# Startup loads moved to one DMA queue, with the second input group loaded early; ScalarE order within a slot and two block-diagonal key slots changed

A Trainium2 kernel in raw Bass, reviewed for correctness before it was run.

## The reference

~~~python
import numpy as np
import jax
import jax.numpy as jnp
def _softmax(x, axis=-1):
    return jax.nn.softmax(x, axis=axis)
def _gelu(x):
    return jax.nn.gelu(x, approximate=True)
def _silu(x):
    return jax.nn.silu(x)
def _sigmoid(x):
    return jax.nn.sigmoid(x)
def _layernorm(x, axis=-1, eps=1e-05):
    m = jnp.mean(x, axis=axis, keepdims=True)
    v = jnp.var(x, axis=axis, keepdims=True)
    return (x - m) / jnp.sqrt(v + eps)
def _scatter_add(tgt, idx, src, axis=0):
    return tgt.at[idx].add(src)
def _segment_sum(src, seg, n):
    return jax.ops.segment_sum(src, seg, n)
kernel_name = 'mk_decoder_postln_d1_seqx_r8_53f84c'
def setup_inputs(seed: int=0):
    np.random.seed(seed)
    _w = jnp.asarray
    def _rec_inputs():
        import jax
        import jax.numpy as jnp
        _rk = jax.random.key(seed)
        x = -0.0003929 + 0.9999 * jax.random.normal(jax.random.fold_in(_rk, 1), (32, 128, 128), jnp.float32)
        _lenS = 128 - jax.random.randint(jax.random.fold_in(_rk, 7), (32,), 0, max(1, 128 // 4) + 1, jnp.int32)
        _lenS2 = 128 - jax.random.randint(jax.random.fold_in(_rk, 8), (32,), 0, max(1, 128 // 4) + 1, jnp.int32)
        _ctx_512P = jax.random.normal(jax.random.fold_in(_rk, 11), (32, 16, 64), jnp.float32)
        _ctx_512c = jax.random.dirichlet(jax.random.fold_in(_rk, 511), 0.3 * jnp.ones((16,), jnp.float32), (32, 128))
        _ctx_512t = jnp.einsum('bsk,bkd->bsd', _ctx_512c, _ctx_512P)
        _ctx_512t = _ctx_512t * jax.lax.rsqrt(jnp.mean(jnp.square(_ctx_512t)) + 1e-12) * 0.953939
        ctx_512 = -1.39393e-06 + 0.999914 * (_ctx_512t + 0.3 * jax.random.normal(jax.random.fold_in(_rk, 611), (32, 128, 64), jnp.float32))
        return (x, ctx_512)
    x, ctx_512 = _rec_inputs()
    def _L0_attn_setup():
        import jax, jax.numpy as jnp
        import numpy as np
        DIM_IN, DIM_OUT, DIM_INNER = (128, 128, 64)
        key = jax.random.key(seed)
        k1, k2, k3, k4 = jax.random.split(key, 4)
        x = jax.random.normal(k1, (4, 256, DIM_IN), dtype=jnp.float32)
        w_qkv = jax.random.uniform(k2, (DIM_INNER * 3, DIM_IN), dtype=jnp.float32, minval=-1.0, maxval=1.0) / np.sqrt(DIM_IN)
        w_out = jax.random.uniform(k3, (DIM_OUT, DIM_INNER), dtype=jnp.float32, minval=-1.0, maxval=1.0) / np.sqrt(DIM_INNER)
        b_out = jax.random.uniform(k4, (DIM_OUT,), dtype=jnp.float32, minval=-1.0, maxval=1.0) / np.sqrt(DIM_INNER)
        return {'x': x, 'w_qkv': w_qkv, 'w_out': w_out, 'b_out': b_out}
    _L0_attn_all = _L0_attn_setup()
    _L0_attn_in = {k: v for k, v in _L0_attn_all.items() if k in ('w_qkv', 'w_out', 'b_out')}
    del _L0_attn_all
    def _L0_xattn_setup():
        import jax, jax.numpy as jnp
        import numpy as np
        HEADS = 16
        D_MODEL = 128
        IMG_MODEL = 64
        D_K = D_MODEL // HEADS
        key = jax.random.key(seed)
        ks = jax.random.split(key, 12)
        B, LQ, LKV = (8, 256, 128)
        s_dm = 1.0 / np.sqrt(D_MODEL)
        s_im = 1.0 / np.sqrt(IMG_MODEL)
        return {'q': jax.random.normal(ks[0], (B, LQ, D_MODEL), jnp.float32), 'k': jax.random.normal(ks[1], (B, LKV, IMG_MODEL), jnp.float32), 'v': jax.random.normal(ks[2], (B, LKV, IMG_MODEL), jnp.float32), 'Wq': jax.random.normal(ks[3], (D_MODEL, D_MODEL), jnp.float32) * s_dm, 'bq': jnp.zeros((D_MODEL,), jnp.float32), 'Wk': jax.random.normal(ks[4], (IMG_MODEL, D_MODEL), jnp.float32) * s_im, 'bk': jnp.zeros((D_MODEL,), jnp.float32), 'Wv': jax.random.normal(ks[5], (IMG_MODEL, D_MODEL), jnp.float32) * s_im, 'bv': jnp.zeros((D_MODEL,), jnp.float32), 'Wo': jax.random.normal(ks[6], (D_MODEL, D_MODEL), jnp.float32) * s_dm, 'bo': jnp.zeros((D_MODEL,), jnp.float32)}
    _L0_xattn_all = _L0_xattn_setup()
    _L0_xattn_in = {k: v for k, v in _L0_xattn_all.items() if k in ('Wq', 'bq', 'Wk', 'bk', 'Wv', 'bv', 'Wo', 'bo')}
    del _L0_xattn_all
    def _L0_ffn_setup():
        import jax, jax.numpy as jnp
        import numpy as np
        QMAX = 127.0
        def _ste_round(v):
            return v + jax.lax.stop_gradient(jnp.round(v) - v)
        def _act_fake_quant(x, clip_factor):
            scale = jax.nn.sigmoid(clip_factor) * jnp.max(jnp.abs(x)) / QMAX
            return jnp.clip(_ste_round(x / scale), -QMAX - 1.0, QMAX) * scale
        def _weight_fake_quant(w):
            scale = jnp.max(jnp.abs(w), axis=1, keepdims=True) / QMAX
            return jnp.clip(_ste_round(w / scale), -QMAX - 1.0, QMAX) * scale
        key = jax.random.key(seed)
        k1, k2, k3, k4 = jax.random.split(key, 4)
        B, S, H, I = (8, 1024, 128, 352)
        return {'x': jax.random.normal(k1, (B, S, H), dtype=jnp.float32), 'clip_x': jnp.full((1,), 4.0, dtype=jnp.float32), 'clip_down': jnp.full((1,), 4.0, dtype=jnp.float32), 'w_gate': jax.random.normal(k2, (I, H), dtype=jnp.float32) * 0.02, 'w_up': jax.random.normal(k3, (I, H), dtype=jnp.float32) * 0.02, 'w_down': jax.random.normal(k4, (H, I), dtype=jnp.float32) * 0.02}
    _L0_ffn_all = _L0_ffn_setup()
    _L0_ffn_in = {k: v for k, v in _L0_ffn_all.items() if k in ('clip_x', 'clip_down', 'w_gate', 'w_up', 'w_down')}
    del _L0_ffn_all
    return {'x': x, 'ctx_512': ctx_512, 'L0_attn_w_qkv': _L0_attn_in['w_qkv'], 'L0_attn_w_out': _L0_attn_in['w_out'], 'L0_attn_b_out': _L0_attn_in['b_out'], 'L0_xattn_Wq': _L0_xattn_in['Wq'], 'L0_xattn_bq': _L0_xattn_in['bq'], 'L0_xattn_Wk': _L0_xattn_in['Wk'], 'L0_xattn_bk': _L0_xattn_in['bk'], 'L0_xattn_Wv': _L0_xattn_in['Wv'], 'L0_xattn_bv': _L0_xattn_in['bv'], 'L0_xattn_Wo': _L0_xattn_in['Wo'], 'L0_xattn_bo': _L0_xattn_in['bo'], 'L0_ffn_clip_x': _L0_ffn_in['clip_x'], 'L0_ffn_clip_down': _L0_ffn_in['clip_down'], 'L0_ffn_w_gate': _L0_ffn_in['w_gate'], 'L0_ffn_w_up': _L0_ffn_in['w_up'], 'L0_ffn_w_down': _L0_ffn_in['w_down']}
def reference(x, ctx_512, L0_attn_w_qkv, L0_attn_w_out, L0_attn_b_out, L0_xattn_Wq, L0_xattn_bq, L0_xattn_Wk, L0_xattn_bk, L0_xattn_Wv, L0_xattn_bv, L0_xattn_Wo, L0_xattn_bo, L0_ffn_clip_x, L0_ffn_clip_down, L0_ffn_w_gate, L0_ffn_w_up, L0_ffn_w_down):
    import jax
    import jax.numpy as jnp
    def _L0_attn_ref(x, w_qkv, w_out, b_out):
        import jax, jax.numpy as jnp
        import numpy as np
        DIM_IN, DIM_OUT, DIM_INNER = (128, 128, 64)
        scale = DIM_INNER ** (-0.5)
        qkv = jnp.einsum('bnd,ed->bne', x, w_qkv)
        q, k, v = jnp.split(qkv, 3, axis=-1)
        sim = jnp.einsum('bid,bjd->bij', q, k) * scale
        n = sim.shape[-1]
        causal = jnp.tril(jnp.ones((n, n), dtype=bool))
        sim = jnp.where(causal[None], sim, -jnp.finfo(sim.dtype).max)
        attn = jax.nn.softmax(sim, axis=-1)
        out = jnp.einsum('bij,bjd->bid', attn, v)
        return jnp.einsum('bnd,od->bno', out, w_out) + b_out
    def _L0_xattn_ref(q, k, v, Wq, bq, Wk, bk, Wv, bv, Wo, bo):
        import jax, jax.numpy as jnp
        import numpy as np
        HEADS = 16
        D_MODEL = 128
        IMG_MODEL = 64
        D_K = D_MODEL // HEADS
        B, LQ, _ = q.shape
        LKV = k.shape[1]
        qh = (q @ Wq + bq).reshape(B, LQ, HEADS, D_K).transpose(0, 2, 1, 3)
        kh = (k @ Wk + bk).reshape(B, LKV, HEADS, D_K).transpose(0, 2, 1, 3)
        vh = (v @ Wv + bv).reshape(B, LKV, HEADS, D_K).transpose(0, 2, 1, 3)
        scale = 1.0 / np.sqrt(D_K)
        scores = jnp.einsum('bhqd,bhkd->bhqk', qh, kh) * scale
        attn = jax.nn.softmax(scores, axis=-1)
        out = jnp.einsum('bhqk,bhkd->bhqd', attn, vh)
        concat = out.transpose(0, 2, 1, 3).reshape(B, LQ, D_MODEL)
        return concat @ Wo + bo
    def _L0_ffn_ref(x, clip_x, clip_down, w_gate, w_up, w_down):
        import jax, jax.numpy as jnp
        import numpy as np
        QMAX = 127.0
        def _ste_round(v):
            return v + jax.lax.stop_gradient(jnp.round(v) - v)
        def _act_fake_quant(x, clip_factor):
            scale = jax.nn.sigmoid(clip_factor) * jnp.max(jnp.abs(x)) / QMAX
            return jnp.clip(_ste_round(x / scale), -QMAX - 1.0, QMAX) * scale
        def _weight_fake_quant(w):
            scale = jnp.max(jnp.abs(w), axis=1, keepdims=True) / QMAX
            return jnp.clip(_ste_round(w / scale), -QMAX - 1.0, QMAX) * scale
        xq = _act_fake_quant(x, clip_x[0])
        gate = jnp.einsum('bsh,ih->bsi', xq, _weight_fake_quant(w_gate))
        up = jnp.einsum('bsh,ih->bsi', xq, _weight_fake_quant(w_up))
        h = _act_fake_quant(jax.nn.silu(gate) * up, clip_down[0])
        return jnp.einsum('bsi,hi->bsh', h, _weight_fake_quant(w_down))
    x = _layernorm(x + _L0_attn_ref(x, L0_attn_w_qkv, L0_attn_w_out, L0_attn_b_out), axis=-1)
    x = _layernorm(x + _L0_xattn_ref(x, ctx_512, ctx_512, L0_xattn_Wq, L0_xattn_bq, L0_xattn_Wk, L0_xattn_bk, L0_xattn_Wv, L0_xattn_bv, L0_xattn_Wo, L0_xattn_bo), axis=-1)
    x = _layernorm(x + _L0_ffn_ref(x, L0_ffn_clip_x, L0_ffn_clip_down, L0_ffn_w_gate, L0_ffn_w_up, L0_ffn_w_down), axis=-1)
    return x
_drawn_inputs = setup_inputs
def setup_inputs(seed=0):
    import zlib
    import numpy as np
    out = dict(_drawn_inputs(seed))
    spreads = {'L0_xattn_bq': (0.0, 0.345),
     'L0_xattn_bk': (0.0, 0.8),
     'L0_xattn_bv': (0.0, 0.1),
     'L0_xattn_bo': (0.0, 0.1)}
    factors = {'L0_ffn_w_gate': 5.699, 'L0_ffn_w_up': 5.582, 'L0_ffn_w_down': 5.626}
    for name, (base, spread) in spreads.items():
        noise = np.random.default_rng([zlib.crc32(name.encode()), seed]).standard_normal(out[name].shape)
        drawn = base * np.exp(spread * noise) if base else spread * noise
        out[name] = jnp.asarray(drawn.astype(out[name].dtype))
    for name, factor in factors.items():
        out[name] = (out[name] * factor).astype(out[name].dtype)
    return out
~~~

## The kernel before

This version passed the check below.

Parts that the change does not touch are left out, as marked.

~~~python
from contextlib import ExitStack
import concourse.bass as bass
from concourse import mybir
ALU = mybir.AluOpType
ACT = mybir.ActivationFunctionType
F32 = mybir.dt.float32
F16 = mybir.dt.float16
BF16 = mybir.dt.bfloat16
X = mybir.AxisListType.X
XY = mybir.AxisListType.XY
P = 128
SEQS = 32
B = 4
GROUPS = SEQS // B
N = B * P
INNER = 64
CTX = 64
HEADS = 16
D_K = 8
STRIPS = 4
HB = HEADS // STRIPS
BANKS = B * STRIPS
FF = 352
RC = 3
ROWS = [min(P, FF - P * r) for r in range(RC)]
EPS = 1e-5
QMAX = 127.0
MAGIC = 12582912.0
NEG = -3.0e38
MAX_HI = 256.0
SELF_SCALE = INNER ** -0.5
CROSS_SCALE = D_K ** -0.5
STACK = 3 * STRIPS * 16
PLACED = HB * 16
SLOTS = BANKS
LOAD_AT, XB_AT, XT_AT, XT_OUT_AT = 0, 0, 0, 1
QP_AT, QP_OUT_AT = 2, 3
SIM_AT, SIM_MAX_AT, PROBS_AT = 4, 5, 6
SPLIT_AT = 4
V1_AT, V1_OUT_AT = 6, 7
CT_AT, CT_OUT_AT = 8, 9
PT_AT, PT_OUT_AT = 9, 10
K_AT, K_HI_AT, K_LO_AT = 10, 11, 11
ATT_AT, Y1_AT, LN1_AT, X1_AT, X1B_AT = 11, (12, 13), 14, 16, 17
V_AT, V_OUT_AT = 13, 14
X1T_AT, X1T_OUT_AT = 17, 18
Q_AT, Q_HI_AT, Q_LO_AT = 19, 20, 21
KBD_AT = (19, 20, 24, 25)
Q2_AT = 27
P1_AT = 26
MAX_AT = P1_AT + 1
MSP_AT, MT_AT, MT_OUT_AT, PLACE_AT = (34, 42), (35, 43), (36, 44), 37
P2_AT = 42
PV_AT = P2_AT + 2
OTS_AT, OT_AT, NORM_AT = PV_AT + STRIPS, PV_AT + STRIPS + 1, PV_AT + STRIPS + 2
CNT_AT, CNT_OUT_AT = 71, 72
O_AT, Y2_AT, STATS2_AT, LN2_AT, AMAX_AT = 79, 80, 81, 82, 98
X2_AT = 92
AMAX_FROM = SLOTS * GROUPS + MAX_AT + 1
END = SLOTS * (GROUPS - 1) + AMAX_AT + 1
KBD_ZERO_AT = (5, 20, 30)
SIGMOID_AT = 33
FFN_WEIGHTS_AT = (8, 22)
KST_SET = 12
KCONST_SET, BV_SET, WOUT_SET, WQK_SET, WVO_SET = 6, 10, 7, 8, 9
WKV_SET, VX_SET, BO_SET = 14, 20, 21
SCALE_X, SCALE_H = 6, 11
def build(nc, x, ctx_in, w_qkv, w_out, b_out, wq, bq, wk, bk, wv, bv, wo, bo, clip_x, clip_down,
          w_gate, w_up, w_down, out):
    with ExitStack() as ctx:
        def sb(name, shape, dt=F32):
            return ctx.enter_context(nc.sbuf_tensor(name, shape, dt))
        def pb(name, shape):
            return ctx.enter_context(nc.psum_tensor(name, shape, F32))
        def sem(name):
            return ctx.enter_context(nc.semaphore(name))
        ident = sb("ident", [P, P])
        ident16 = sb("ident16", [P, P], F16)
        identb = sb("identb", [P, P], BF16)
        maskf = sb("maskf", [P, P])
        maskb = sb("maskb", [P, P], BF16)
        ones = sb("ones", [P, P])
        kcol = sb("kcol", [P, 2, 4])
        kconst = sb("kconst", [P, 1])
# ... lines 85 to 87 left out
        wout_t = sb("wout_t", [INNER, P])
        bout_b = sb("bout_b", [P, P])
        wq_sb = sb("wq_sb", [P, P])
        wk2 = sb("wk2", [P, P])
        wv2 = sb("wv2", [P, P])
        wo_sb = sb("wo_sb", [P, P])
        bo_b = sb("bo_b", [P, P])
        bq_c = sb("bq_c", [P, 1])
        bk_c = sb("bk_c", [P, 1])
        bv_c = sb("bv_c", [P, 1])
        clips = sb("clips", [1, 2])
        wgu = sb("wgu", [P, 2 * RC, P])
        wd_sb = sb("wd_sb", [P, FF])
        wqk = sb("wqk", [P, P])
        wvo = sb("wvo", [P, P])
# ... lines 103 to 118 left out
        xt = [sb(f"xt{i}", [P, B, P]) for i in range(2)]
        ct = [sb(f"ct{i}", [P, B, CTX]) for i in range(2)]
        cs = [sb(f"cs{i}", [P, B, 2, CTX], F16) for i in range(2)]
        xb = sb("xb", [P, B, P])
        x_t = sb("x_t", [P, N])
# ... lines 124 to 143 left out
        hid_flat = hid[:].rearrange("p c r n -> p (c r n)")
        kbd = [hid_flat[:, 8 * N * i:8 * N * (i + 1)].bitcast(F16).rearrange("p (g b j k) -> p g b j k", g=HB, b=B, j=STRIPS) for i in range(3)]
        q1 = [sb(f"q1_{i}", [P, HB, N], F16) for i in range(2)]
        q2 = [sb(f"q2_{i}", [P, HB, N], F16) for i in range(2)]
        kst = sb("kst", [P, HB, N], F16)
        vx_all = sb("vx_all", [P, 3, B, HEADS, 32])
        vx = [vx_all[:, i] for i in range(3)]
        mx = sb("mx", [P, B, HB, STRIPS])
        msp = sb("msp", [P, B, HEADS, 2], F16)
        m_t = sb("m_t", [2 * HEADS, N], F16)
        ex = [sb(f"ex{i}", [P, HB, P]) for i in range(4)]
        ots = [sb(f"ots{i}", [P, STRIPS, P]) for i in range(2)]
        rden = sb("rden", [P, STRIPS, HB])
        cn = [sb(f"cn{i}", [P, B, P]) for i in range(2)]
        cn_t = sb("cn_t", [P, N])
# ... lines 159 to 166 left out
        OT = pb("OT", [P, N])
        G = [pb(f"G{i}", [P, N]) for i in range(3)]
        w_first = sem("w_first")
        w_cross = sem("w_cross")
        w_ffn = sem("w_ffn")
        x_loaded = [sem(f"x_loaded{i}") for i in range(2)]
        c_loaded = [sem(f"c_loaded{i}") for i in range(2)]
# ... lines 174 to 291 left out
        GATE = [S1[:, 0, :], S1[:, 1, :], OT[:]]
        UP = [G[0][:], G[1][:], G[2][:]]
# ... lines 294 to 321 left out
        def ffn_weights_vector(dve):
            n = [0]
            def step(instruction):
                n[0] += 1
                instruction.then_inc(fw_step, 1)
                dve.wait_ge(fw_step, n[0])
            dve.wait_ge(w_ffn, 112)
            step(nc.vector.tensor_reduce(wgu_amax[:], wgu[:], X, ALU.max, apply_absolute_value=True))
            step(nc.vector.tensor_scalar(wgu_s[:], wgu_amax[:], 1.0 / QMAX, None, ALU.mult))
# ... lines 331 to 341 left out
        def ffn_weights_tensor(pe):
# ... lines 343 to 346 left out
            for r in range(RC):
                nc.tensor.transpose(OT[0:ROWS[r], P * r:P * r + P], wd_sb[:, P * r:P * r + ROWS[r]], ident[:])
            nc.tensor.matmul(OT[:, P * RC:P * RC + P], ones[:], wd_diag[:], start=True, stop=True).then_inc(fw_pe, 1)
        def ffn_weights_scalar(act):
            act.wait_ge(fw_pe, 1)
            nc.scalar.activation(wgu_t[:, 0:4, :], S2[:, 0, :].rearrange("p (c i) -> p c i", c=4), ACT.Copy, bias=-MAGIC).then_inc(fw_done, 1)
            nc.scalar.activation(wgu_t[:, 4:6, :], S2[:, 1, 0:2 * P].rearrange("p (c i) -> p c i", c=2), ACT.Copy, bias=-MAGIC).then_inc(fw_done, 1)
            nc.scalar.activation(wd_t[:, 0:2, :], OT[:, 0:2 * P].rearrange("p (c i) -> p c i", c=2), ACT.Copy, bias=-MAGIC).then_inc(fw_done, 1)
            nc.scalar.activation(wd_t[0:ROWS[2], 2, :], OT[0:ROWS[2], 2 * P:3 * P], ACT.Copy, bias=-MAGIC).then_inc(fw_done, 1)
            nc.scalar.activation(wds_b[:], OT[:, 3 * P:4 * P], ACT.Copy).then_inc(fw_done, 1)
            nc.scalar.activation(clip_e[:], clips[:], ACT.Exp, scale=-1.0).then_inc(fw_done, 1)
        def ffn_sync(sp):
            for c in range(GROUPS):
                sp.wait_ge(out_ready, B * (c + 1))
                sp.dma_start(out[B * c:B * c + B].rearrange("b s d -> s b d"), ob[c % 2]).then_inc(stored[c % 2], 16)
            for i in range(2):
                sp.wait_ge(stored[i], 16 * GROUPS // 2)
        def ffn_pool(pool):
            pool.wait_ge(x2_done, 2 * GROUPS)
            pool.wait_ge(x2h_done, 2 * GROUPS)
            pool.wait_ge(sc_step, SCALE_X)
            for c in range(GROUPS):
# ... lines 369 to 374 left out
                pool.wait_ge(up_done, c + 1)
                nc.gpsimd.tensor_tensor(hid[0:ROWS[2], c, 2, :], up[c % 2][0:ROWS[2], :], gate[n % 3][0:ROWS[2], :], ALU.mult).then_inc(h2_done, 1)
                pool.wait_ge(h2_done, c + 1)
                nc.gpsimd.memset(hid[ROWS[2]:P, c, 2, :], 0.0).then_inc(pool_set, 1)
                pool.wait_ge(pool_set, KST_SET + c + 1)
            def quantise_2(c):
# ... lines 381 to 397 left out
        def ffn_scalar(act):
# ... lines 399 to 402 left out
            for c in range(GROUPS):
                if c + 1 < GROUPS:
                    input_out(c + 1)
                for r in range(RC):
                    n, m = RC * c + r, ROWS[r]
                    act.wait_ge(pe_gu, n + 1)
                    if n == 0:
# ... lines 410 to 441 left out
        def ffn_tensor(pe):
# ... lines 443 to 458 left out
            for c in range(GROUPS):
# ... lines 460 to 462 left out
                for r in range(RC):
                    n, m = RC * c + r, ROWS[r]
                    up_to(pe, gate_done, n - 2, RC * GROUPS)
                    if c >= 1:
# ... lines 467 to 473 left out
            for c in range(GROUPS):
# ... lines 475 to 479 left out
                for b in range(B):
                    for r in range(RC):
                        last = nc.tensor.matmul(G[c % 2][:, P * b:P * b + P], hq[c % 2][0:ROWS[r], r, P * b:P * b + P], wd_t[0:ROWS[r], r, :],
                                                start=(r == 0), stop=(r == RC - 1))
                last.then_inc(pe_down, 1)
        def ffn_vector(dve):
# ... lines 486 to 511 left out
            for c in range(GROUPS):
# ... lines 513 to 519 left out
                if c >= 1:
                    dve.wait_ge(h2_done, c)
                    nc.vector.tensor_reduce(hmax[0:ROWS[2], 2 * c - 1:2 * c], hid[0:ROWS[2], c - 1, 2, :], X, ALU.max,
                                            apply_absolute_value=True).then_inc(hmax_done, 1)
                dve.wait_ge(h01_done, 2 * c + 2)
                nc.vector.tensor_reduce(hmax[:, 2 * c:2 * c + 1], hid[:, c, 0:2, :], XY, ALU.max,
                                        apply_absolute_value=True).then_inc(hmax_done, 1)
            dve.wait_ge(h2_done, GROUPS)
            nc.vector.tensor_reduce(hmax[0:ROWS[2], 2 * GROUPS - 1:2 * GROUPS], hid[0:ROWS[2], GROUPS - 1, 2, :], X, ALU.max,
                                    apply_absolute_value=True).then_inc(hmax_done, 1)
            dve.wait_ge(hmax_done, 2 * GROUPS)
# ... lines 531 to 535 left out
                dve.wait_ge(hb_done, c + 1)
                up_to(dve, pe_down, c - 1, GROUPS)
                nc.vector.tensor_scalar(hq[c % 2][:, 0:2, :], ha[c % 2][:, 0:2, :], -MAGIC, None, ALU.add).then_inc(hq_done, 1)
            quantise(0)
            for i in range(GROUPS + 1):
                if i < GROUPS:
                    c = i
                    dve.wait_ge(pe_down, c + 1)
                    up_to(dve, y3_done, c - 1, GROUPS)
                    nc.vector.tensor_tensor(z[c % 2], G[c % 2][:].rearrange("p (b d) -> p b d", b=B),
                                            wds_c[:].unsqueeze(1).broadcast_to([P, B, P]), ALU.mult).then_inc(z_done, 1)
                if i + 1 < GROUPS:
                    quantise(i + 1)
                if i >= 1:
                    c = i - 1
                    dve.wait_ge(y3_done, c + 1)
                    if c >= 1:
                        dve.wait_ge(ln3_step, 4 * c)
                    for b in range(B):
                        nc.vector.bn_stats(st3[:, b, :], y3[c % 4][:, b, :]).then_inc(st3_done, 1)
                    for b in range(B):
                        dve.wait_ge(st3_done, B * c + b + 1)
                        nc.vector.bn_aggr(mv3[:, b, :], st3[:, b, :]).then_inc(mv3_done, 1)
        block = ctx.enter_context(nc.Block())
        @block.sync
        def _(sp):
            def load_x(t):
                up_to(sp, pe_xt, t - 1, GROUPS)
                up_to(sp, xb_done, t - 1, GROUPS)
                sp.dma_start(xt[t % 2][:], x[B * t:B * t + B].rearrange("b s d -> s b d")).then_inc(x_loaded[t % 2], 16)
            def load_ctx(t):
                up_to(sp, cs_done, t - 1, GROUPS)
                sp.dma_start(ct[t % 2][:], ctx_in[B * t:B * t + B].rearrange("b s d -> s b d")).then_inc(c_loaded[t % 2], 16)
            load_x(0)
            sp.dma_start(wqkv_sb[:], w_qkv.rearrange("(a e) d -> e a d", a=3)).then_inc(w_first, 16)
            sp.dma_start(wout_sb[:], w_out).then_inc(w_first, 16)
            load_ctx(0)
            for slot in range(END):
                t = due(slot, LOAD_AT)
                if t is not None and t + 1 < GROUPS:
                    load_x(t + 1)
                    load_ctx(t + 1)
                t = due(slot, K_HI_AT)
                if t is not None:
                    sp.wait_ge(kh_done, t + 1)
                    up_to(sp, kbd_done, STRIPS * t, STRIPS * GROUPS)
                    if t == 0:
                        sp.wait_ge(pool_set, KST_SET)
                    for s, part in ((0, k_hi), (2, k_hi), (1, k_lo)):
                        if s == 2 and due(slot, K_HI_AT + 2 * SLOTS) is not None:
                            place_maxima(sp, t - 2, 1)
                        if s == 1:
                            sp.wait_ge(km_done, t + 1)
                        for g in range(HB):
                            sp.dma_start(kst[s:P:4, g, :], part[32 * g:32 * g + 32, :]).then_inc(k_stacked, 16)
                t = due(slot, K_HI_AT + 2 * SLOTS)
                if t is not None and t + 2 >= GROUPS:
                    place_maxima(sp, t, 1)
                t = due(slot, Q_HI_AT)
                if t is not None:
                    sp.wait_ge(qh_done, t + 1)
                    up_to(sp, s1_filled, BANKS * (t - 1), BANKS * GROUPS)
                    if t >= 2:
                        sp.wait_ge(q_copied[t % 2], 16 * (t // 2))
                    if t == 0:
                        sp.wait_ge(pool_set, KST_SET)
                    for s, part in enumerate((q_hi, q_hi, q_lo)):
                        if s == 2:
                            sp.wait_ge(qm_done, t + 1)
                        for g in range(HB):
                            sp.dma_start(q1[t % 2][s:P:4, g, :], part[32 * g:32 * g + 32, :]).then_inc(q_stacked[t % 2], 16)
                t = due(slot, Q2_AT)
                if t is not None:
                    sp.wait_ge(q_stacked[t % 2], STACK * (t // 2 + 1))
                    up_to(sp, s2_filled, BANKS * (t - 1), BANKS * GROUPS)
                    sp.dma_start(q2[t % 2][:], q1[t % 2][:]).then_inc(q_copied[t % 2], 16)
            ffn_sync(sp)
        @block.gpsimd
        def _(pool):
# ... lines 615 to 620 left out
            nc.gpsimd.affine_select(out=maskf[:], in_=maskf[:], compare_op=ALU.is_ge, fill=NEG, base=0,
                                    pattern=[[-1, P]], channel_multiplier=1).then_inc(pool_set, 1)
            for k, (row, fill) in enumerate(((3, MAX_HI), (19, 1.0))):
                nc.gpsimd.affine_select(out=kcol[:, k, :], in_=kcol[:, k, :], compare_op=ALU.not_equal, fill=fill,
                                        base=-row, pattern=[[-32, 4]], channel_multiplier=1).then_inc(pool_set, 1)
# ... lines 626 to 639 left out
            for slot in range(END):
                t = due(slot, XB_AT)
                if t is not None:
                    pool.wait_ge(x_loaded[t % 2], 16 * (t // 2 + 1))
                    if t == 0:
                        pool.wait_ge(w_first, 48)
                    up_to(pool, y1_done, B * t, B * GROUPS)
                    nc.gpsimd.tensor_tensor(xb[:], xt[t % 2][:], bout_b[:].unsqueeze(1).broadcast_to([P, B, P]), ALU.add).then_inc(xb_done, 1)
                if slot in KBD_ZERO_AT:
                    nc.gpsimd.memset(kbd[KBD_ZERO_AT.index(slot)], 0.0).then_inc(kbd_zero, 1)
                t = due(slot, X1B_AT)
                if t is not None:
                    pool.wait_ge(x1_done, 2 * (t + 1))
                    pool.wait_ge(x1h_done, 2 * (t + 1))
                    if t == 0:
                        pool.wait_ge(dve_set, BO_SET)
                    nc.gpsimd.tensor_tensor(xres[:, t], x1[:], bo_b[:].unsqueeze(1).broadcast_to([P, B, P]), ALU.add).then_inc(x1b_done, 1)
                t = due(slot, SPLIT_AT)
                if t is not None:
                    split_ctx(t)
                t = due(slot, PLACE_AT)
                if t is not None:
                    place_maxima(pool, t, 0)
                t = due(slot, LN1_AT)
                if t is not None:
                    pool.wait_ge(mv1_done, B * (t + 1))
                    up_to(pool, x1_done, 2 * t, 2 * GROUPS)
                    norm_factors(pool, ln1_step, 4 * t, mv1, ln1)
                    pool.wait_ge(ln1_step, 4 * t + 4)
                    up_to(pool, pe_x1t, t, GROUPS)
                    for b in (2, 3):
                        nc.gpsimd.tensor_scalar(x1[:, b, :], y1[:, b, :], ln1[:, 1, b:b + 1], ln1[:, 3, b:b + 1],
                                                ALU.mult, ALU.add).then_inc(x1h_done, 1)
                t = due(slot, LN2_AT)
                if t is not None:
                    pool.wait_ge(mv2_done, B * (t + 1))
                    up_to(pool, x2_done, 2 * t, 2 * GROUPS)
                    norm_factors(pool, ln2_step, 4 * t, mv2, ln2)
                    pool.wait_ge(ln2_step, 4 * t + 4)
                    for b in (2, 3):
                        nc.gpsimd.tensor_scalar(xres[:, t, b, :], y2[:, b, :], ln2[:, 1, b:b + 1], ln2[:, 3, b:b + 1],
                                                ALU.mult, ALU.add).then_inc(x2h_done, 1)
            ffn_pool(pool)
        @block.scalar
        def _(act):
            act.dma_start(bout_b[:], b_out.unsqueeze(0).broadcast_to([P, P])).then_inc(w_first, 16)
            act.dma_start(wk2[0:CTX, :], wk).then_inc(w_cross, 16)
            act.dma_start(wk2[CTX:P, :], wk).then_inc(w_cross, 16)
            act.dma_start(wv2[0:CTX, :], wv).then_inc(w_cross, 16)
            act.dma_start(wv2[CTX:P, :], wv).then_inc(w_cross, 16)
            act.dma_start(wq_sb[:], wq).then_inc(w_cross, 16)
            act.dma_start(wo_sb[:], wo).then_inc(w_cross, 16)
            act.dma_start(bq_c[:], bq.unsqueeze(1)).then_inc(w_cross, 16)
            act.dma_start(bk_c[:], bk.unsqueeze(1)).then_inc(w_cross, 16)
            act.dma_start(bv_c[:], bv.unsqueeze(1)).then_inc(w_cross, 16)
            act.dma_start(bo_b[:], bo.unsqueeze(0).broadcast_to([P, P])).then_inc(w_cross, 16)
            act.dma_start(clips[:, 0:1], clip_x.unsqueeze(0)).then_inc(w_ffn, 16)
            act.dma_start(clips[:, 1:2], clip_down.unsqueeze(0)).then_inc(w_ffn, 16)
            for k, w in enumerate((w_gate, w_up)):
                act.dma_start(wgu[:, RC * k:RC * k + 2, :], w[0:2 * P, :].rearrange("(r p) d -> p r d", p=P)).then_inc(w_ffn, 16)
                act.dma_start(wgu[0:ROWS[2], RC * k + 2, :], w[2 * P:FF, :]).then_inc(w_ffn, 16)
            act.dma_start(wd_sb[:], w_down).then_inc(w_ffn, 16)
            def copy_out(dst, src, done):
                nc.scalar.activation(dst, src, ACT.Copy).then_inc(done, 1)
            for slot in range(END):
                for b in range(B):
                    t = due(slot, OTS_AT + STRIPS * b)
                    if t is not None:
                        n = B * t + b
                        act.wait_ge(pv_done, STRIPS * (n + 1))
                        up_to(act, pe_ot, n - 1, B * GROUPS)
                        copy_out(ots[n % 2][:], OT[:], ot_done)
                t = due(slot, XT_OUT_AT)
                if t is not None:
                    act.wait_ge(pe_xt, t + 1)
                    up_to(act, pe_sim, t, GROUPS)
                    up_to(act, pe_v1, t, GROUPS)
                    copy_out(x_t[:], G[1][:], xt_done)
                t = due(slot, QP_OUT_AT)
                if t is not None:
                    act.wait_ge(pe_qp, t + 1)
                    copy_out(qp_t[:], G[1][:], qp_done)
                t = due(slot, V1_OUT_AT)
                if t is not None:
                    act.wait_ge(pe_v1, t + 1)
                    up_to(act, pe_att, t, GROUPS)
                    copy_out(v1[:], G[2][:], v1_done)
                t = due(slot, PROBS_AT)
                if t is not None:
                    act.wait_ge(sim_bias, t + 1)
                    for b in range(B):
                        nc.scalar.activation(probs[:, b, :], G[1][:, P * b:P * b + P], ACT.Exp, bias=nbias[:, b:b + 1],
                                             scale=SELF_SCALE, accum_out=rowsum[:, b:b + 1]).then_inc(p_done, 1)
                t = due(slot, CT_OUT_AT)
                if t is not None:
                    act.wait_ge(pe_ct, t + 1)
                    copy_out(c_t[:], G[2][:, 0:N // 2].bitcast(F16), ct_done)
                t = due(slot, PT_OUT_AT)
                if t is not None:
                    act.wait_ge(pe_pt, t + 1)
                    copy_out(probs_t[:], G[1][:], pt_done)
                t = due(slot, K_HI_AT)
                if t is not None:
                    act.wait_ge(pe_k, t + 1)
                    up_to(act, k_stacked, STACK * t, STACK * GROUPS)
                    nc.scalar.activation(k_hi[:], G[2][:], ACT.Identity, bias=bk_c[:, 0:1]).then_inc(kh_done, 1)
                t = due(slot, V_OUT_AT)
                if t is not None:
                    act.wait_ge(pe_v, t + 1)
                    if t == 0:
                        act.wait_ge(dve_set, VX_SET)
                    up_to(act, pv_done, BANKS * (t - 2), BANKS * GROUPS)
                    copy_out(vx[t % 3][:, :, :, 0:D_K], G[2][:].rearrange("p (b h d) -> p b h d", b=B, d=D_K), v_done)
                t = due(slot, X1_AT)
                if t is not None:
# ... lines 755 to 761 left out
                if t is not None:
                    act.wait_ge(pe_x1t, t + 1)
                    copy_out(x1_t[:], G[2][:], x1t_done)
                t = due(slot, Q_HI_AT)
                if t is not None:
                    act.wait_ge(pe_q, t + 1)
                    if t >= 1:
                        act.wait_ge(q_stacked[(t - 1) % 2], STACK * ((t - 1) // 2 + 1))
                    nc.scalar.activation(q_hi[:], G[2][:], ACT.Identity, bias=bq_c[:, 0:1]).then_inc(qh_done, 1)
                for half in range(2):
                    t = due(slot, MT_OUT_AT[half])
                    if t is not None:
                        act.wait_ge(pe_mt, 2 * t + half + 1)
                        if t >= 1:
                            act.wait_ge(m_placed[half], PLACED * t)
                        cols = slice(half * N // 2, (half + 1) * N // 2)
                        copy_out(m_t[:, cols], G[0][0:2 * HEADS, 0:N // 2].bitcast(F16)[:, cols], mt_done)
                t = due(slot, X2_AT)
                if t is not None:
                    act.wait_ge(ln2_step, 4 * (t + 1))
                    for b in (0, 1):
                        nc.scalar.activation(xres[:, t, b, :], y2[:, b, :], ACT.Identity, bias=ln2[:, 3, b:b + 1],
                                             scale=ln2[:, 1, b:b + 1]).then_inc(x2_done, 1)
                t = due(slot, CNT_OUT_AT)
                if t is not None:
                    act.wait_ge(pe_cnt, t + 1)
                    up_to(act, pe_o, t, GROUPS)
                    copy_out(cn_t[:], G[0][:], cnt_done)
                if slot == FFN_WEIGHTS_AT[1]:
                    ffn_weights_scalar(act)
                t, k = bank_due(slot, P2_AT)
                if t is not None:
                    n = BANKS * t + k
                    act.wait_ge(s2_filled, n + 1)
                    up_to(act, pv_done, n - 3, BANKS * GROUPS)
                    nc.scalar.activation(ex[n % 4][:], S2[:, n % 2, :], ACT.Exp, scale=CROSS_SCALE).then_inc(exp_done, 1)
            ffn_scalar(act)
        @block.tensor
        def _(pe):
            pe.wait_ge(w_first, 48)
            pe.wait_ge(pool_set, 8)
            nc.tensor.matmul(S1[:, 0, 0:P], wqkv_sb[:, 0, :], wqkv_sb[:, 1, :], start=True, stop=True).then_inc(pe_set, 1)
            nc.tensor.transpose(S1[0:INNER, 1, 0:P], wout_sb[:], ident[:]).then_inc(pe_set, 1)
            pe.wait_ge(dve_set, WOUT_SET)
            nc.tensor.matmul(S2[:, 0, 0:P], wqkv_sb[:, 2, :], wout_t[:], start=True, stop=True).then_inc(pe_set, 1)
            def transpose4(bank, src, done):
                for b in range(B):
                    last = nc.tensor.transpose(bank[:, P * b:P * b + P], src(b), ident[:])
                last.then_inc(done, 1)
            def product4(bank, lhs, rhs, done):
                for b in range(B):
                    last = nc.tensor.matmul(bank[:, P * b:P * b + P], lhs(b), rhs(b), start=True, stop=True)
                last.then_inc(done, 1)
            users = (
                [(OT_AT + STRIPS * b, norm_done, B, b + 1) for b in range(B)]
                + [(MT_AT[half], mt_done, 2, half + 1) for half in range(2)]
                + [(CNT_AT, cnt_done, 1, 1), (O_AT, y2_done, B, B)],
                [(XT_AT, xt_done, 1, 1), (QP_AT, qp_done, 1, 1), (SIM_AT, p_done, B, B), (PT_AT, pt_done, 1, 1), (ATT_AT, y1_done, B, B)],
                [(V1_AT, v1_done, 1, 1), (CT_AT, ct_done, 1, 1), (K_AT, km_done, 1, 1), (V_AT, v_done, 1, 1),
                 (X1T_AT, x1t_done, 1, 1), (Q_AT, qm_done, 1, 1)],
            )
            def bank_free(i, slot):
                before = [(at + SLOTS * min((slot - 1 - at) // SLOTS, GROUPS - 1), at, done, per, first)
                          for at, done, per, first in users[i] if at < slot]
                if before:
                    when, at, done, per, first = max(before, key=lambda user: user[0])
                    pe.wait_ge(done, per * ((when - at) // SLOTS) + first)
            for slot in range(END):
                t, k = bank_due(slot, P2_AT)
                if t is not None:
                    n = BANKS * t + k
                    b, j = k // STRIPS, k % STRIPS
                    if k % 8 == 0:
                        pe.wait_ge(m_placed[k // 8], PLACED * (t + 1))
# ... lines 836 to 843 left out
                if t is not None:
                    n = BANKS * t + k
                    b, g = k // HB, k % HB
                    if k == 0:
                        pe.wait_ge(kbd_done, STRIPS * (t + 1))
                        pe.wait_ge(q_stacked[t % 2], STACK * (t // 2 + 1))
                    up_to(pe, s1_read, n - 1, BANKS * GROUPS)
# ... lines 851 to 872 left out
                if t is not None:
                    pe.wait_ge(qp_done, t + 1)
                    nc.tensor.matmul(G[1][:], identb[:], maskb[:].unsqueeze(1).broadcast_to([P, B, P]), start=True, stop=False)
                    for b in range(B):
                        last = nc.tensor.matmul(G[1][:, P * b:P * b + P], qp_t[:, P * b:P * b + P], x_t[:, P * b:P * b + P],
# ... lines 878 to 917 left out
                if t is not None:
                    pe.wait_ge(x1t_done, t + 1)
                    if t == 0:
                        pe.wait_ge(w_cross, 160)
                    nc.tensor.matmul(G[2][:], wq_sb[:], x1_t[:], start=True, stop=True).then_inc(pe_q, 1)
                for b in range(B):
                    t = due(slot, OT_AT + STRIPS * b)
                    if t is not None:
                        pe.wait_ge(ot_done, B * t + b + 1)
                        bank_free(0, slot)
                        for j in range(STRIPS):
                            last = nc.tensor.transpose(G[0][:, P * j:P * j + P], ots[(B * t + b) % 2][:, j, :], ident[:])
                        last.then_inc(pe_ot, 1)
                for half in range(2):
                    t = due(slot, MT_AT[half])
# ... lines 933 to 945 left out
                if t is not None:
                    pe.wait_ge(cnt_done, t + 1)
                    bank_free(0, slot)
                    product4(G[0], lambda b: cn_t[:, P * b:P * b + P], lambda b: wo_sb[:], pe_o)
                if slot == QP_AT:
                    pe.wait_ge(w_cross, 160)
                    pe.wait_ge(dve_set, BV_SET)
                    nc.tensor.matmul(S2[:, 1, 0:P], bv_b[:], wo_sb[:], start=True, stop=True).then_inc(pe_set, 1)
                if slot == FFN_WEIGHTS_AT[1]:
                    ffn_weights_tensor(pe)
                t, last_k = bank_due(slot, PV_AT)
                if t is None or last_k % STRIPS == 0:
                    banks = ()
                else:
                    banks = (last_k - 1, last_k) if last_k % STRIPS == 1 else (last_k,)
                for k in banks:
                    n = BANKS * t + k
                    b, j = k // STRIPS, k % STRIPS
                    pe.wait_ge(exp_done, n + 1)
                    if j == 0:
                        up_to(pe, ot_done, B * t + b, B * GROUPS)
                    for g in range(HB):
                        last = nc.tensor.matmul(OT[32 * g:32 * g + 32, P * j:P * j + P], vx[t % 3][:, b, HB * g + j, :],
                                                ex[n % 4][:, g, :], start=True, stop=True)
                    last.then_inc(pv_done, 1)
            ffn_tensor(pe)
        @block.vector
        def _(dve):
# ... lines 974 to 977 left out
            nc.vector.memset(ones[:], 1.0).then_inc(dve_set, 1)
            nc.vector.memset(wgu[96:P, 2:2 * RC:RC, :], 1.0).then_inc(dve_set, 1)
            nc.vector.tensor_reduce(kconst[:], kcol[:], XY, ALU.add).then_inc(dve_set, 1)
            dve.wait_ge(pe_set, 2)
# ... lines 982 to 984 left out
            nc.vector.tensor_copy(wvo[:], S2[:, 0, 0:P]).then_inc(dve_set, 1)
            dve.wait_ge(w_cross, 160)
            dve.wait_ge(dve_set, 4)
            nc.vector.tensor_scalar(bv_b[:], ones[:], bv_c[:, 0:1], None, ALU.mult).then_inc(dve_set, 1)
            nc.vector.tensor_copy(wk_hi[:], wk2[:]).then_inc(dve_set, 1)
            nc.vector.tensor_copy(wv_hi[:], wv2[:]).then_inc(dve_set, 1)
            dve.wait_ge(dve_set, 12)
            nc.vector.tensor_tensor(wk_lo[:], wk2[:], wk_hi[:], ALU.subtract).then_inc(dve_set, 1)
            nc.vector.tensor_tensor(wv_lo[:], wv2[:], wv_hi[:], ALU.subtract).then_inc(dve_set, 1)
            for v in vx:
                nc.vector.memset(v[:, :, :, D_K + 1:32], 0.0).then_inc(dve_set, 1)
# ... lines 996 to 1003 left out
            for slot in range(END):
# ... lines 1005 to 1030 left out
                if t is not None:
                    dve.wait_ge(kh_done, t + 1)
                    up_to(dve, k_stacked, STACK * t, STACK * GROUPS)
                    nc.vector.scalar_tensor_tensor(k_lo[:], G[2][:], bk_c[:, 0:1], k_hi[:], ALU.add, ALU.subtract).then_inc(km_done, 1)
                for half in range(2):
                    t = due(slot, Y1_AT[half])
# ... lines 1037 to 1050 left out
                if t is not None:
                    dve.wait_ge(qh_done, t + 1)
                    if t >= 1:
                        dve.wait_ge(q_stacked[(t - 1) % 2], STACK * ((t - 1) // 2 + 1))
                    nc.vector.scalar_tensor_tensor(q_lo[:], G[2][:], bq_c[:, 0:1], q_hi[:], ALU.add, ALU.subtract).then_inc(qm_done, 1)
                for b in range(B):
                    t = due(slot, NORM_AT + STRIPS * b)
                    if t is not None:
                        n = B * t + b
                        ot = G[0][:].rearrange("p (j g e) -> p j g e", j=STRIPS, e=32)
                        dve.wait_ge(pe_ot, n + 1)
                        up_to(dve, norm_done, n, B * GROUPS)
                        nc.vector.reciprocal(rden[:], ot[:, :, :, D_K]).then_inc(rden_done, 1)
                        dve.wait_ge(rden_done, n + 1)
                        up_to(dve, pe_cnt, t - 1, GROUPS)
                        nc.vector.tensor_tensor(cn[t % 2][:, b, :].rearrange("p (g j d) -> p j g d", g=HB, j=STRIPS), ot[:, :, :, 0:D_K],
                                                rden[:].unsqueeze(3).broadcast_to([P, STRIPS, HB, D_K]), ALU.mult).then_inc(norm_done, 1)
                t = due(slot, Y2_AT)
                if t is not None:
# ... lines 1070 to 1101 left out
                if slot == 2:
                    dve.wait_ge(pe_set, 4)
                    nc.vector.tensor_tensor(bo_b[:], bo_b[:], S2[:, 1, 0:P], ALU.add).then_inc(dve_set, 1)
            ffn_vector(dve)
_INS = ["x", "ctx_512", "L0_attn_w_qkv", "L0_attn_w_out", "L0_attn_b_out", "L0_xattn_Wq", "L0_xattn_bq", "L0_xattn_Wk",
        "L0_xattn_bk", "L0_xattn_Wv", "L0_xattn_bv", "L0_xattn_Wo", "L0_xattn_bo", "L0_ffn_clip_x", "L0_ffn_clip_down",
        "L0_ffn_w_gate", "L0_ffn_w_up", "L0_ffn_w_down"]
def kernel(**inputs):
# ... lines 1110 to 1115 left out
    for name in _INS:
        a = _np.ascontiguousarray(inputs[name])
        arrays[f"in_{name}_dram"] = a
        args.append(nc.dram_tensor(f"in_{name}_dram", a.shape, _mybir.dt.from_np(a.dtype), kind="ExternalInput").ap())
    args.append(nc.dram_tensor("out_dram", (32, 128, 128), _mybir.dt.float32, kind="ExternalOutput").ap())
# ... lines 1121 to 1124 left out
~~~

## The change

The weight loads leave the ScalarE queue and are issued by the sync engine in order of first use, so that ScalarE starts its pipeline without first issuing eighteen DMAs. The second group of `x` and context is requested ahead of the feed-forward weights. In each ScalarE slot the copy of `OT` into `ots` now follows the other evacuations and the exponential, and the last two block-diagonal key builds run one slot earlier.

~~~diff
--- before.py
+++ after.py
@@ -44,9 +44,9 @@
 ATT_AT, Y1_AT, LN1_AT, X1_AT, X1B_AT = 11, (12, 13), 14, 16, 17
 V_AT, V_OUT_AT = 13, 14
 X1T_AT, X1T_OUT_AT = 17, 18
 Q_AT, Q_HI_AT, Q_LO_AT = 19, 20, 21
-KBD_AT = (19, 20, 24, 25)
+KBD_AT = (19, 20, 23, 24)
 Q2_AT = 27
 P1_AT = 26
 MAX_AT = P1_AT + 1
 MSP_AT, MT_AT, MT_OUT_AT, PLACE_AT = (34, 42), (35, 43), (36, 44), 37
@@ -568,12 +568,31 @@
                 sp.dma_start(ct[t % 2][:], ctx_in[B * t:B * t + B].rearrange("b s d -> s b d")).then_inc(c_loaded[t % 2], 16)
             load_x(0)
             sp.dma_start(wqkv_sb[:], w_qkv.rearrange("(a e) d -> e a d", a=3)).then_inc(w_first, 16)
             sp.dma_start(wout_sb[:], w_out).then_inc(w_first, 16)
+            sp.dma_start(bout_b[:], b_out.unsqueeze(0).broadcast_to([P, P])).then_inc(w_first, 16)
             load_ctx(0)
+            sp.dma_start(wk2[0:CTX, :], wk).then_inc(w_cross, 16)
+            sp.dma_start(wk2[CTX:P, :], wk).then_inc(w_cross, 16)
+            sp.dma_start(wv2[0:CTX, :], wv).then_inc(w_cross, 16)
+            sp.dma_start(wv2[CTX:P, :], wv).then_inc(w_cross, 16)
+            sp.dma_start(wq_sb[:], wq).then_inc(w_cross, 16)
+            sp.dma_start(wo_sb[:], wo).then_inc(w_cross, 16)
+            sp.dma_start(bq_c[:], bq.unsqueeze(1)).then_inc(w_cross, 16)
+            sp.dma_start(bk_c[:], bk.unsqueeze(1)).then_inc(w_cross, 16)
+            sp.dma_start(bv_c[:], bv.unsqueeze(1)).then_inc(w_cross, 16)
+            sp.dma_start(bo_b[:], bo.unsqueeze(0).broadcast_to([P, P])).then_inc(w_cross, 16)
+            load_x(1)
+            load_ctx(1)
+            sp.dma_start(clips[:, 0:1], clip_x.unsqueeze(0)).then_inc(w_ffn, 16)
+            sp.dma_start(clips[:, 1:2], clip_down.unsqueeze(0)).then_inc(w_ffn, 16)
+            for k, w in enumerate((w_gate, w_up)):
+                sp.dma_start(wgu[:, RC * k:RC * k + 2, :], w[0:2 * P, :].rearrange("(r p) d -> p r d", p=P)).then_inc(w_ffn, 16)
+                sp.dma_start(wgu[0:ROWS[2], RC * k + 2, :], w[2 * P:FF, :]).then_inc(w_ffn, 16)
+            sp.dma_start(wd_sb[:], w_down).then_inc(w_ffn, 16)
             for slot in range(END):
                 t = due(slot, LOAD_AT)
-                if t is not None and t + 1 < GROUPS:
+                if t is not None and 1 <= t < GROUPS - 1:
                     load_x(t + 1)
                     load_ctx(t + 1)
                 t = due(slot, K_HI_AT)
                 if t is not None:
@@ -681,35 +700,11 @@
                                                 ALU.mult, ALU.add).then_inc(x2h_done, 1)
             ffn_pool(pool)
         @block.scalar
         def _(act):
-            act.dma_start(bout_b[:], b_out.unsqueeze(0).broadcast_to([P, P])).then_inc(w_first, 16)
-            act.dma_start(wk2[0:CTX, :], wk).then_inc(w_cross, 16)
-            act.dma_start(wk2[CTX:P, :], wk).then_inc(w_cross, 16)
-            act.dma_start(wv2[0:CTX, :], wv).then_inc(w_cross, 16)
-            act.dma_start(wv2[CTX:P, :], wv).then_inc(w_cross, 16)
-            act.dma_start(wq_sb[:], wq).then_inc(w_cross, 16)
-            act.dma_start(wo_sb[:], wo).then_inc(w_cross, 16)
-            act.dma_start(bq_c[:], bq.unsqueeze(1)).then_inc(w_cross, 16)
-            act.dma_start(bk_c[:], bk.unsqueeze(1)).then_inc(w_cross, 16)
-            act.dma_start(bv_c[:], bv.unsqueeze(1)).then_inc(w_cross, 16)
-            act.dma_start(bo_b[:], bo.unsqueeze(0).broadcast_to([P, P])).then_inc(w_cross, 16)
-            act.dma_start(clips[:, 0:1], clip_x.unsqueeze(0)).then_inc(w_ffn, 16)
-            act.dma_start(clips[:, 1:2], clip_down.unsqueeze(0)).then_inc(w_ffn, 16)
-            for k, w in enumerate((w_gate, w_up)):
-                act.dma_start(wgu[:, RC * k:RC * k + 2, :], w[0:2 * P, :].rearrange("(r p) d -> p r d", p=P)).then_inc(w_ffn, 16)
-                act.dma_start(wgu[0:ROWS[2], RC * k + 2, :], w[2 * P:FF, :]).then_inc(w_ffn, 16)
-            act.dma_start(wd_sb[:], w_down).then_inc(w_ffn, 16)
             def copy_out(dst, src, done):
                 nc.scalar.activation(dst, src, ACT.Copy).then_inc(done, 1)
             for slot in range(END):
-                for b in range(B):
-                    t = due(slot, OTS_AT + STRIPS * b)
-                    if t is not None:
-                        n = B * t + b
-                        act.wait_ge(pv_done, STRIPS * (n + 1))
-                        up_to(act, pe_ot, n - 1, B * GROUPS)
-                        copy_out(ots[n % 2][:], OT[:], ot_done)
                 t = due(slot, XT_OUT_AT)
                 if t is not None:
                     act.wait_ge(pe_xt, t + 1)
                     up_to(act, pe_sim, t, GROUPS)
@@ -794,8 +789,15 @@
                     n = BANKS * t + k
                     act.wait_ge(s2_filled, n + 1)
                     up_to(act, pv_done, n - 3, BANKS * GROUPS)
                     nc.scalar.activation(ex[n % 4][:], S2[:, n % 2, :], ACT.Exp, scale=CROSS_SCALE).then_inc(exp_done, 1)
+                for b in range(B):
+                    t = due(slot, OTS_AT + STRIPS * b)
+                    if t is not None:
+                        n = B * t + b
+                        act.wait_ge(pv_done, STRIPS * (n + 1))
+                        up_to(act, pe_ot, n - 1, B * GROUPS)
+                        copy_out(ots[n % 2][:], OT[:], ot_done)
             ffn_scalar(act)
         @block.tensor
         def _(pe):
             pe.wait_ge(w_first, 48)
~~~

## The check

The check is the build for the chip, then a run in the instruction-level simulator with its race detector on. The run must end, and the outputs must be finite and agree with the reference within bounds. The ways it can end:

A. it passes
B. a data race: two accesses to the same memory (SBUF, PSUM or DRAM) that nothing orders, a PSUM bank conflict among them
C. a semaphore race: a wait that different increments can meet, or an increment or clear that is not ordered with a wait and can change what the wait sees
D. deadlock or hang: instructions wait on each other for ever, whether the build finds the cycle, the simulator stops, or the run times out
E. NaN or inf turns up in an output or on the way
F. wrong values: finite, but they differ from the reference by more than the check allows
G. a read of memory that was never written or still holds another tile's data, or an access out of bounds
H. the build refuses the kernel: no space, an operand or instruction that the hardware rules do not allow, or a check of the builder such as low-precision accumulation
I. the chip stops the program with an error

## The review, before the run

Four things change: who issues the startup DMAs, where the second group's loads sit in SP's program, where the `ots` copy sits in ScalarE's program order, and the slots of two `kbd` builds. The arithmetic is untouched. Slot s of each engine is taken as its s-th loop trip, with 16 slots per group.

**Startup loads.**
- `w_first` receives `wqkv_sb`, `wout_sb` and `bout_b`: 3 x 16 = 48, matching `wait_ge(w_first, 48)`.
- `w_cross` receives ten DMAs, 160, matching the waits on PE and VectorE.
- `w_ffn` receives two clips, four `wgu` pieces and `wd_sb`: seven DMAs, 112, matching `dve.wait_ge(w_ffn, 112)`.
- No visible wait uses a partial total, so completion order among these DMAs does not matter.
- ScalarE reads `bk_c`, `bq_c` and `clips` without a direct DMA wait. Issuing the DMAs itself never ordered those reads.
- `bq_c` is covered by `pe_q`, since PE waits `w_cross` 160 first. `bk_c` goes through `pe_k`, whose weights VectorE prepares after the same wait. `clips` goes through `fw_pe`, behind VectorE's `w_ffn` wait.
- The `wgu` memset covers partitions 96 to 127 and the DMA of the short chunk covers 0 to 95, so they are disjoint.

**Early `load_x(1)` and `load_ctx(1)`.** Their reuse counts are t - 1 = 0, the same no-wait case as the old call at slot 0. They write `xt[1]` and `ct[1]` for the first time. The loop condition `1 <= t < GROUPS - 1` gives loads 2 to 7, so each of the eight groups is loaded once. The `x_loaded[t % 2]` and `c_loaded[t % 2]` totals are unchanged. Nothing in the startup list waits on another engine, so SP cannot stall before the loop.

**`ots` copy at the end of the slot.** This deserves the least trust, because earlier waits in the slot now delay `ot_done`.
- The copy falls at slots 48 + 4b. At slot 48 ScalarE first does exp k = 6, which needs `s2_filled` 7 from PE slot 48 and `pv_done` 3.
- PE needs `ot_done` 1 only at slot 49, for the transposes and for PV k = 4. PE fills S2 for k = 6 before that, so there is no cycle.
- In general, exp at slot 44 + 4b needs `pv_done` 4b - 1, which is PV k = 4b - 2 at PE slot 42 + 4b. PE consumes the new `ot_done` at slot 45 + 4b.
- The other ScalarE work now ahead of the copy depends on earlier slots. X1 (16 mod 16 = 0) needs pool LN1 at slot 14. Q_HI and the first MT_OUT (4) need PE slot 3. CNT_OUT (8) needs PE slot 7. The second MT_OUT (12) needs PE slot 11, and X2 (12) needs pool LN2 ten slots before. None needs the same slot's `ot_done`.
- `OT` is protected by `pv_done` before the read and `ot_done` before PV's j == 0 overwrite. `ots[n % 2]` is protected by `up_to(act, pe_ot, n - 1, ...)`.
- The exp does not borrow the copy's wait: reuse of `ex[n % 4]` has its own `pv_done` n - 3. CNT_OUT and MT_OUT also carry their own `pe_o` and `m_placed` waits.
- G[0] is still handed over by `bank_free`.

**`kbd` slots.** The visible ScalarE and pool loops leave VectorE as the builder, though its lines are omitted.
- The first two strips stay at slots 19 and 20, so the stacked-key dependency is met before 23 and 24. Stacking is issued at SP slot 11, and its `place_maxima` for group t - 2 needs ScalarE slot 12.
- `kbd[t % 3]` was last read for group t - 3, at PE slot 16t + 9, before 16t + 23.
- The zero fills at pool slots 5, 20 and 30 precede the builds at 19, 35 and 51.
- PE still waits `kbd_done` 4(t + 1), and SP still waits 4t before overwriting `kst`. Four increments per group are unchanged.

**Shapes, numerics, memory.** DMA operands are identical, no allocation changes, and no value depends on the new order. The remaining doubt is an omitted VectorE line that depends on the old `KBD_AT` slots.

A 93%, B 2%, C 1%, D 2%, E 0.3%, F 0.7%, G 0.5%, H 0.3%, I 0.2%.

Forecast: A

## The result

The version passed the check.

## Which parts matter

Each of these was run through the same check:

- the change without its part at lines 572 to 575 (from `load_ctx(0)`) of the kernel before: deadlocked ("DeadlockException: Deadlock detected! / simulate(): machine quiescent with 30 timeline(s) still parked — deadlock: /   core 0 I-1967: parked on SemWait { wait: SyncWait { sync_type: semaphore, id: 100, ant_name: Some("w_first"), wait_mode: sem_ge_imm, wait_value: Some(48), wait_reg: None }, receive_overhead_ns: 12 }")
- the change without its part at lines 685 to 701 (from `act.dma_start(bout_b[:], b_out.unsqueeze(0).broadcast_to([P, P])).then`) of the kernel before: failed with a data race ("RaceCondition: Single-core race (core 0) / WRITE(bout_b) without proper synchronization with prior op WRITE(bout_b) that updates w_first to 16, but this WRITE only waited on w_first >= 0. Both are SDMA packets (numbered per (queue, engine) ring, over the whole run, in the order their producers registered them): prior is packets on HWDGE queue of Activation (qActDynamicHW) engines 0,1,2,3,4,5,6,7,8,9,10,11,12,13,14,15 (#0 on engine 0); current is packets on HWDGE queue of SP (qSPDynamicHW) engines 0,1,2,3,4,5,6,7,8,9,10,11,12,13,14,15 (#3 on engine 0): di")
- the change without its part at lines 705 to 711 (from `for b in range(B):`) of the kernel before: failed with a data race ("RaceCondition: Single-core race (core 0) / WRITE(ots0) without proper synchronization with prior op WRITE(ots0) which is Activation instruction #56, but this WRITE is only synchronized with Activation instructions through #54. / Prior Instruction I-1085 : ACT Activation wait:S[pv_done]>=4 out=[dt.float32@ots0_set:[[512, 128], [1, 512]]] in=[dt.float32@OT_set:[[512, 128], [1, 512]], 0, 1, 0] func=ActivationFunctionType.Copy  update:S[ot_done]++1")

## Why

As far as the printed code shows, the change holds because each relocated piece keeps its waits, and no wait it relies on is met by a different set of increments.

**Startup counts.** The new SP list supplies three increments of 16 to `w_first`, ten to `w_cross` and seven to `w_ffn`. These give 48, 160 and 112, the values in `pe.wait_ge(w_first, 48)`, `dve.wait_ge(w_cross, 160)` and `dve.wait_ge(w_ffn, 112)`. The visible waits use the full totals, so the order in which these DMAs land does not matter.

Two runs show that the insertion and the removal must go together.
- Without the SP insertion, `bout_b` is loaded by nobody. SP still issues `wqkv_sb` and `wout_sb` before its loop, which gives 32. PE's first line and Pool's slot-0 wait both ask for 48. No program holds the missing 16, so this is a lost increment and not a cycle. The tool reports `Some("w_first")` with `wait_value: Some(48)`.
- Without the ScalarE removal, SP and ScalarE both load `bout_b`. The tool reports "WRITE(bout_b) without proper synchronization with prior op WRITE(bout_b)", on the Activation and SP queues.

**Early second group.** `load_x(1)` and `load_ctx(1)` now precede the loop, and `1 <= t < GROUPS - 1` makes the loop load groups 2 to 7. With the old condition kept, group 1 would be loaded twice. `x_loaded[1]` would then run 16 ahead, and the wait for group 3 (32) could be met too early. That slip was not run.

**The `ots` copy.** Its two waits moved with it. `act.wait_ge(pv_done, STRIPS * (n + 1))` orders the read of `OT` after the PV matmuls. `up_to(act, pe_ot, n - 1, B * GROUPS)` orders the reuse of `ots[n % 2]`.

Take 16 slots per group. At ScalarE slot 48, the exponential now ahead of the copy is k = 6. It needs `s2_filled` 7, from PE slot 48, and `pv_done` 3, from PE slot 46. PE first needs `ot_done` 1 at slot 49, so at this slot ScalarE's exponential does not wait for work behind the copy. Putting the copy after the k = 8 exponential at slot 50 would close a cycle, because that one needs S2 filled at PE slot 50, past PE's `ot_done` wait. That was not run.

With the old copy left at the top of the slot, each copy runs twice. The tool reports "WRITE(ots0) without proper synchronization with prior op WRITE(ots0)". The prior instruction waits `pv_done` >= 4, which is n = 0. The message does not identify the second write. The extra increments would also double `ot_done`.

**Key builds.** `KBD_AT` moves only its last two entries, by one slot. PE still waits `kbd_done` at `STRIPS * (t + 1)`, and four builds per group remain.

**Not settled.** The three runs show that halves of a move were needed together. None isolates the copy's new position, the early second group or `KBD_AT`. The VectorE builder lines are left out above, so for that part only the pass of the whole version speaks.

## On a chip

The pass does not show that startup is faster on a chip: the Trainium skill's page "DMA: Bandwidth & Descriptors" says that DMAs issued from SP and from ScalarE run on the same 16 engines, so moving them changes mainly which sequencer spends the issue time. The same page says completion is not FIFO per issuing engine, which the visible waits on the startup loads tolerate because they ask for full totals. Timing and numerical agreement on a chip rest on nothing shown here.

## The review in hindsight

The forecast of A was right. The deciding step was to count both sides of the move and then to test the new ScalarE order for a cycle: "PE needs `ot_done` 1 only at slot 49, for the transposes and for PV k = 4. PE fills S2 for k = 6 before that, so there is no cycle." The counts "3 x 16 = 48" and "seven DMAs, 112" closed the startup part, and the run without the SP insertion confirmed that the third `w_first` increment is needed.

The check that ScalarE's reads of the bias columns and `clips` were never ordered by its issuing their DMAs was also useful, because it traced `bq_c`, `bk_c` and `clips` to PE and VectorE waits.

One small flaw is notation. The copies are placed at slots 48 + 4b, but the general argument uses "exp at slot 44 + 4b", so b means two different things. The numbers agree once b is shifted by one. The remaining doubt about omitted VectorE lines was stated openly, and no separate run tests it.

## What to carry to other kernels

When DMAs move from one engine's queue to another, add up the increments per semaphore over both programs: a lost load left a 48 wait parked for ever, and a load kept in both places raced on its destination. When a prologue takes over the first trip of a loop, check that the loop's condition now skips that trip. When an instruction moves within an engine's slot, carry its waits along, remove the old copy, and check that nothing newly ahead of it waits for work that depends on its own increment.
